# A change to a kernel

A Trainium2 kernel in Tile for eight cores. Each change is traced through the code before it is run; then its result is given, and at the end why.

## The inputs

From the reference program:

~~~python
kernel_name = 'mk_prb_d1_jaxref_r4_0938ef'
~~~

The reference program's inputs, by name, type and shape, before any split over the cores:

~~~text
L0_attn_x: bfloat16 [2, 4096, 256]
L0_attn_norm_w: bfloat16 [256]
L0_attn_in_proj_w: bfloat16 [1024, 256]
L0_attn_conv_w: bfloat16 [512, 1, 4]
L0_attn_conv_b: bfloat16 [512]
L0_attn_x_proj_w: bfloat16 [48, 512]
L0_attn_dt_proj_w: bfloat16 [512, 16]
L0_attn_dt_proj_b: bfloat16 [512]
L0_attn_A_log: bfloat16 [512, 16]
L0_attn_D_param: bfloat16 [512]
L0_attn_out_proj_w: bfloat16 [256, 512]
L0_ffn_gate_w: bfloat16 [8, 256]
L0_ffn_w1: bfloat16 [8, 512, 256]
L0_ffn_w2: bfloat16 [8, 256, 512]
L0_ffn_w3: bfloat16 [8, 512, 256]
~~~

## The kernel

This version passes the check below. Lines that stand in the diff are not repeated here, as marked.

~~~python
import contextlib
import numpy as np
import concourse.bass as bass
from concourse import mybir
G8 = [list(range(8))]
F32 = mybir.dt.float32
BF = mybir.dt.bfloat16
AL = mybir.AluOpType
AF = mybir.ActivationFunctionType
ET = mybir.EngineType
PSUM = bass.MemoryType.PSUM
DRAM = bass.MemoryType.DRAM
NCH = 4
K = 512
# ... lines 15 to 21 stand in the diff
    return {
        "L0_attn_conv_w": (q, None, None),
        "L0_attn_conv_b": (q,),
        "L0_attn_x_proj_w": (None, q),
        "L0_attn_dt_proj_w": (q, None),
        "L0_attn_dt_proj_b": (q,),
        "L0_attn_A_log": (q, None),
        "L0_attn_D_param": (q,),
        "L0_ffn_w1": (e, None, None),
        "L0_ffn_w2": (e, None, None),
        "L0_ffn_w3": (e, None, None),
    }
def kernel(tc, ins, outs):
    nc = tc.nc
    out = outs[0]
    I = {k.replace("L0_attn_", "").replace("L0_ffn_", ""): v for k, v in ins.items()}
    V, S, P, T = nc.vector, nc.scalar, nc.gpsimd, nc.tensor
    es = contextlib.ExitStack()
    with es:
        es.enter_context(tc.manual_schedule(engines={ET.PE, ET.Activation, ET.DVE, ET.Pool}))
        def pool(name, bufs, **kw):
            return es.enter_context(tc.tile_pool(name=name, bufs=bufs, **kw))
        cp = pool("const", 1)
        w1p = pool("work1", 1)
        wk = pool("work", 2)
        dram = pool("dram", 1, space=DRAM)
        psG = pool("psG", 3, space=PSUM)
        psB = pool("psB", 2, space=PSUM)
        psY = pool("psY", 1, space=PSUM)
        setup_stack = contextlib.ExitStack()
        sp = setup_stack.enter_context(tc.tile_pool(name="setup", bufs=1))
        def pg(shape, dt=F32):
            return psG.tile(shape, dt, name="pg", tag="pg")
        pid = nc.sync.partition_id()
        bt, qt = pid // 4, pid % 4
        bpe = T.partition_id() // 4
        def allgather(pairs):
            with tc.collective(replica_groups=G8, shared_outs=[p[0] for p in pairs], sems=1) as cc:
                (recv,) = cc.sems
                inc = 0
# ... lines 62 to 109 stand in the diff
        r1 = cp.tile([128, NCH, 2], F32, name="r1")
        E1, E2 = 1e-5, float(np.finfo(np.float32).eps)
        xst = {}
        xgs = {}
        def stats(c0, c1):
            for c in range(c0, c1):
                for b in range(2):
                    st = wk.tile([128, 6], F32, name="bst")
                    V.bn_stats(st[:], xo[:, c, b, :])
                    V.bn_aggr(mv[:, c, b, :], st[:])
            sl = slice(c0, c1)
            V.tensor_scalar(ssc[:, sl], mv[:, sl, :, 1], 1.0 + E2, E1 * E2, AL.mult, AL.add)
            V.tensor_scalar(r1[:, sl], mv[:, sl, :, 1], E1, None, AL.add)
            S.activation(ssc[:, sl], ssc[:, sl], AF.Sqrt)
            S.activation(r1[:, sl], r1[:, sl], AF.Sqrt)
            V.reciprocal(ssc[:, sl], ssc[:, sl])
            V.reciprocal(r1[:, sl], r1[:, sl])
        def xs_prep(c):
            xs = sp.tile([128, 2, 256], BF, name="xs")
            for b in range(2):
                V.tensor_scalar(xs[:, b, :], xo[:, c, b, :], mv[:, c, b, 0:1], ssc[:, c, b:b + 1], AL.subtract, AL.mult)
            ps = pg([128, 4, 128], BF)
            for b in range(2):
                for h in range(2):
                    T.transpose(ps[:, b * 2 + h, :], xs[:, b, h * 128:(h + 1) * 128], identb[:])
            t = cp.tile([128, 8, 64], BF, name=f"xst{c}")
            V.tensor_copy(t[:].rearrange("p (x a) k -> p x a k", a=2), ps[:].rearrange("p x (k a) -> p x a k", a=2))
            xst[c] = t
        def xs_gather(c):
            if c > 0:
                tail = w1p.tile([128, 8, 2], BF, name="tail")
                V.tensor_copy(tail[:], xgs[c - 1][:, :, K:K + 2])
            xg = w1p.tile([128, 8, 2 + K], BF, name="xg")
            if c == 0:
                V.memset(xg[:, :, 0:2], 0.0)
            else:
# ... lines 146 to 191 stand in the diff
            v = xgs[c][:].rearrange("p (b y) k -> p b y k", b=2)
# ... lines 193 to 199 stand in the diff
                for dlt in range(4):
                    s_, off = TAPS[a][dlt]
                    for h in range(2):
# ... lines 203 to 213 stand in the diff
            pat = "R p f -> S (R p) f"
            allgather([(g[i][:], sv[16 * i:16 * i + 16, :], pat, "repeat") for i in range(3)])
            D[c]["g"] = g
        def pre_z(c):
            sz = wk.tile([128, 2, K], BF, name="sz")
            for a in range(2):
                ps = pg([128, K])
                for h in range(2):
# ... lines 222 to 270 stand in the diff
            for s in range(SG):
# ... lines 272 to 312 stand in the diff
            if g == 0:
                d["y"] = [psY.tile([128, K], F32, name=f"y{a}") for a in range(2)]
                for a in range(2):
# ... lines 316 to 336 stand in the diff
            fin = w1p.tile([128, 2, 256], BF, name="fin")
            ps = pg([128, 2, 256])
# ... lines 339 to 348 stand in the diff
            d = D.setdefault(("m", c), {})
            dwb = w1p.tile([128, 8, 256], BF, name="dwb")
            nc.sync.dma_start(out=dwb[:], in_=dwd[:, c * 256:(c + 1) * 256].unsqueeze(0).broadcast_to([128, 8, 256]))
            d["dwb"] = dwb
            d["ym"] = psY.tile([128, 2, 256], F32, name="ym")
        def moe_y(c, e):
            d = D[("m", c)]
            for m in range(2):
# ... lines 357 to 485 stand in the diff
            for h in range(2):
                T.transpose(ps[:, h * 128:(h + 1) * 128], wo[:, h, q * 128:(q + 1) * 128], identb[:])
            V.tensor_copy(woT[:, q, :], ps[:])
        for c in range(2, NCH):
# ... lines 490 to 533 stand in the diff
~~~

## The check

Each version is built for the chip and then run in the instruction-level simulator with its race detector on. The run must end, and the outputs must be finite and agree with the reference within bounds. A version can fail by a data race, a semaphore race, a deadlock, NaN or inf, wrong values, a read of memory that it has not written, or a refusal by the build. The simulator fills memory that was never written with NaN and refuses most reads of bytes that still belong to an earlier tile. Tile gives a tile its slot at its first write; tiles of one tag take their slots in the order in which the code first writes them, while other ready work may be reordered; a deadlock over slots is found when the kernel is built. The race detector takes semaphore waits and drains, with what follows from them, as order. Queue order serves between TensorE's matmuls and transposes, except in the row-tile case below; on another engine it does not order a compute instruction's write after an earlier compute instruction's read, whatever the distance. It also counts as data races, when nothing orders them, two engines on one PSUM bank and 32-partition quadrant, reads included; two matmuls from different row tiles of one tiling mode into one bank and quadrant; and two Pool instructions in which different Q7 cores both read or both write the same 16 partitions, the cores being counted from each operand's start partition. A wait on an engine's compute instruction covers its earlier compute instructions. Most reads of SBUF or PSUM bytes last written under another tensor's name are refused, padding included.

## Change 1, to the kernel above

~~~diff
--- before.py
+++ after.py
@@ -15,7 +15,6 @@
 SG = 2
 NG = 16 // SG
 LOOK = 4
-BURST = 2
 def input_shard_spec():
     q = ("core_b", "hbm")
     e = ("core_a", "core_b", "hbm")
@@ -62,48 +61,58 @@
                 for o, i, pat, kind in pairs:
                     inc += cc.remote_dma_broadcast_einops(o, i, remote_sem=recv, **{kind: pat})
                 cc.wait_inc(recv, inc, acquire=[p[0] for p in pairs])
-        xo = cp.tile([128, NCH, 2, 256], BF, name="xo")
-        xsrc = I["x"].rearrange("b (c r p) d -> p r c b d", c=NCH, r=8)
-        for c in range(NCH):
-            nc.sync.dma_start(out=xo[:, c], in_=xsrc[:, bass.ds(pid, 1), c].rearrange("p o b d -> p (o b) d"))
         p_ = np.arange(128)
         msk = np.stack([(p_ // 64 == b).astype(np.float32) for b in range(2)])
         cst = np.concatenate([np.eye(128), (p_[:, None] % 16 == np.arange(16)[None, :])], axis=1).astype(np.float32)
         cstT = nc.inline_tensor(cst, name="cstT")
         mskT = nc.inline_tensor(msk, name="mskT")
+        xo = cp.tile([128, NCH, 2, 256], BF, name="xo")
+        xsrc = I["x"].rearrange("b (c r p) d -> p r c b d", c=NCH, r=8)
+        def ldx(c):
+            nc.sync.dma_start(out=xo[:, c], in_=xsrc[:, bass.ds(pid, 1), c].rearrange("p o b d -> p (o b) d"))
+        def load(shape, src, name, eng):
+            t = sp.tile(shape, BF, name=name)
+            eng.dma_start(out=t[:], in_=src)
+            return t
+        ldx(0)
         cstf = cp.tile([128, 144], F32, name="cstf")
         S.dma_start(out=cstf[:], in_=cstT[:])
         identf, self_ = cstf[:, 0:128], cstf[:, 128:144]
+        warm = cp.tile([1, 1], F32, name="warm")
+        V.memset(warm[:], 1.0)
+        S.activation(warm[:], warm[:], AF.Sqrt)
         wx = sp.tile([128, 2, 256], BF, name="wx")
         nc.sync.dma_start(out=wx[:, 0, :], in_=I["in_proj_w"][bass.ds(qt * 128, 128), :])
         nc.sync.dma_start(out=wx[:, 1, :], in_=I["in_proj_w"][bass.ds(qt * 128 + 512, 128), :])
-        mask = cp.tile([128, 1], F32, name="mask")
-        nc.sync.dma_start(out=mask[:], in_=mskT[bass.ds(bt, 1), :].rearrange("o p -> p o"))
-        def load(shape, src, name):
-            t = sp.tile(shape, BF, name=name)
-            S.dma_start(out=t[:], in_=src)
-            return t
+        convw_ = load([128, 4], I["conv_w"].rearrange("p o j -> p (o j)"), "convw_", S)
+        normw_ = load([128, 2], I["norm_w"].rearrange("(h p) -> p h", p=128), "normw_", S)
+        w1 = sp.tile([128, 4, 256], BF, name="w1")
+        w3 = sp.tile([128, 4, 256], BF, name="w3")
+        w2 = sp.tile([128, 2, 512], BF, name="w2")
+        wo = sp.tile([128, 2, 512], BF, name="wo")
+        nc.sync.dma_start(out=w1[:], in_=I["w1"].rearrange("o (i p) d -> p (o i) d", p=128))
+        for c in range(1, NCH):
+            ldx(c)
+        def late_loads():
+            r = {}
+            r["convb"] = load([128, 1], I["conv_b"].rearrange("(p o) -> p o", o=1), "convb_", S)
+            r["xpw"] = load([48, 128], I["x_proj_w"][:, :], "xpw", S)
+            r["dtw"] = load([128, 16], I["dt_proj_w"][:, :], "dtw", S)
+            r["gw"] = load([8, 256], I["gate_w"][:, :], "gw_", S)
+            S.dma_start(out=w3[:], in_=I["w3"].rearrange("o (i p) d -> p (o i) d", p=128))
+            nc.sync.dma_start(out=w2[:], in_=I["w2"].rearrange("o (h p) i -> p (o h) i", p=128))
+            mask = cp.tile([128, 1], F32, name="mask")
+            nc.sync.dma_start(out=mask[:], in_=mskT[bass.ds(bt, 1), :].rearrange("o p -> p o"))
+            r["mask"] = mask
+            r["dtb"] = load([128, 1], I["dt_proj_b"].rearrange("(p o) -> p o", o=1), "dtb_", nc.sync)
+            r["alog"] = load([128, 16], I["A_log"][:, :], "alog_", nc.sync)
+            r["dvec"] = load([128, 1], I["D_param"].rearrange("(p o) -> p o", o=1), "dvec_", nc.sync)
+            nc.sync.dma_start(out=wo[:], in_=I["out_proj_w"].rearrange("(h p) i -> p h i", p=128))
+            return r
         def tof32(t, shape, name):
             t2 = cp.tile(shape, F32, name=name)
             V.tensor_copy(t2[:], t[:])
             return t2
-        convw_ = load([128, 4], I["conv_w"].rearrange("p o j -> p (o j)"), "convw_")
-        convb_ = load([128, 1], I["conv_b"].rearrange("(p o) -> p o", o=1), "convb_")
-        normw_ = load([128, 2], I["norm_w"].rearrange("(h p) -> p h", p=128), "normw_")
-        xpw = load([48, 128], I["x_proj_w"][:, :], "xpw")
-        dtw = load([128, 16], I["dt_proj_w"][:, :], "dtw")
-        dtb_ = load([128, 1], I["dt_proj_b"].rearrange("(p o) -> p o", o=1), "dtb_")
-        alog_ = load([128, 16], I["A_log"][:, :], "alog_")
-        dvec_ = load([128, 1], I["D_param"].rearrange("(p o) -> p o", o=1), "dvec_")
-        gw_ = load([8, 256], I["gate_w"][:, :], "gw_")
-        w1 = sp.tile([128, 4, 256], BF, name="w1")
-        w3 = sp.tile([128, 4, 256], BF, name="w3")
-        w2 = sp.tile([128, 2, 512], BF, name="w2")
-        wo = sp.tile([128, 2, 512], BF, name="wo")
-        S.dma_start(out=w1[:], in_=I["w1"].rearrange("o (i p) d -> p (o i) d", p=128))
-        S.dma_start(out=w3[:], in_=I["w3"].rearrange("o (i p) d -> p (o i) d", p=128))
-        S.dma_start(out=w2[:], in_=I["w2"].rearrange("o (h p) i -> p (o h) i", p=128))
-        S.dma_start(out=wo[:], in_=I["out_proj_w"].rearrange("(h p) i -> p h i", p=128))
         identb = cp.tile([128, 128], BF, name="identb")
         mv = cp.tile([128, NCH, 2, 2], F32, name="mv")
         ssc = cp.tile([128, NCH, 2], F32, name="ssc")
@@ -146,46 +155,75 @@
                 V.tensor_copy(xg[:, :, 0:2], tail[:])
             allgather([(xg[:, :, 2:2 + K].rearrange("p x (r k) -> p x r k", r=8), xst[c][:], "R p x k -> S p x R k", "repeat")])
             xgs[c] = xg
+        V.tensor_copy(identb[:], identf)
         stats(0, 1)
-        V.tensor_copy(identb[:], identf)
+        L = late_loads()
+        mask = L["mask"]
         xs_prep(0)
         xs_gather(0)
         convw = tof32(convw_, [128, 4], "convw")
-        convb = tof32(convb_, [128, 1], "convb")
         normw = tof32(normw_, [128, 2], "normw")
         wxf = sp.tile([128, 5, 256], F32, name="wxf")
         for dlt in range(4):
             V.tensor_scalar(wxf[:, dlt, :], wx[:, 0, :], convw[:, 3 - dlt:4 - dlt], None, AL.mult)
-        V.tensor_copy(wxf[:, 4, :], wx[:, 1, :])
+        P.tensor_copy(wxf[:, 4, :], wx[:, 1, :])
         wT = cp.tile([128, 2, 5, 128], BF, name="wT")
-        for h in range(2):
-            for lo, hi in ((0, 4), (4, 5)):
+        for lo, hi in ((0, 4), (4, 5)):
+            for h in range(2):
                 ps = pg([128, 4, 128])
                 for k in range(lo, hi):
                     T.transpose(ps[:, k - lo, :], wxf[:, k, h * 128:(h + 1) * 128], identf)
                 V.tensor_scalar(wT[:, h, lo:hi, :], ps[:, :hi - lo, :], normw[:, h:h + 1], None, AL.mult)
         xpT = cp.tile([128, 48], BF, name="xpT")
         ps = pg([128, 48], BF)
-        T.transpose(ps[:], xpw[:], identb[:48, :48])
+        T.transpose(ps[:], L["xpw"][:], identb[:48, :48])
         V.tensor_copy(xpT[:], ps[:])
-        dtr = sp.tile([128, 8, 16], BF, name="dtr")
-        V.tensor_copy(dtr[:], dtw[:, None, :].broadcast_to([128, 8, 16]))
+        convb = tof32(L["convb"], [128, 1], "convb")
+        stats(1, NCH)
+        wst = sp.tile([128, 3072], BF, name="wst")
+        def wst13(n):
+            wsrc = (w1, w3)[n]
+            for h in range(2):
+                ps = pg([128, 512], BF)
+                for i in range(4):
+                    T.transpose(ps[:, i * 128:(i + 1) * 128], wsrc[:, i, h * 128:(h + 1) * 128], identb[:])
+                V.tensor_copy(wst[:, n * 1024 + h * 512:n * 1024 + (h + 1) * 512], ps[:])
+        def wst2():
+            for i2 in range(2):
+                ps = pg([128, 512], BF)
+                for i1 in range(2):
+                    i = i2 * 2 + i1
+                    for h in range(2):
+                        T.transpose(ps[:, i1 * 256 + h * 128:i1 * 256 + (h + 1) * 128], w2[:, h, i * 128:(i + 1) * 128], identb[:])
+                V.tensor_copy(wst[:, 2048 + i2 * 512:2048 + (i2 + 1) * 512], ps[:])
+        wall = cp.tile([128, 8, 3072], BF, name="wall")
+        def wall_gather(k3):
+            allgather([(wall[:, :, k3 * 1024:(k3 + 1) * 1024], wst[:, k3 * 1024:(k3 + 1) * 1024], "R p f -> S p R f", "repeat")])
+        wst13(0)
+        wall_gather(0)
+        def late_weights():
+            dtr = sp.tile([128, 8, 16], BF, name="dtr")
+            V.tensor_copy(dtr[:], L["dtw"][:, None, :].broadcast_to([128, 8, 16]))
+            ps = pg([128, 128], BF)
+            T.transpose(ps[:], dtr[:].rearrange("p a b -> p (a b)"), identb[:])
+            V.tensor_scalar(dtsel[:], ps[:], mask[:], None, AL.mult)
+            V.memset(bsel[:], 0.0)
+            V.tensor_scalar(bsel[:, 0, 0:16], self_, mask[:], None, AL.mult)
+            V.tensor_scalar(bsel[:, 1, 32:48], self_, mask[:], None, AL.mult)
+            V.tensor_copy(dtb[:], L["dtb"][:])
+            V.tensor_copy(dvec[:], L["dvec"][:])
+            V.tensor_scalar(diagD[:], identf, dvec[:], None, AL.mult)
+            V.memset(ones16[:], 1.0)
+            V.memset(carry[:], 0.0)
+            V.tensor_copy(alog[:], L["alog"][:])
         dtsel = cp.tile([128, 128], BF, name="dtsel")
-        ps = pg([128, 128], BF)
-        T.transpose(ps[:], dtr[:].rearrange("p a b -> p (a b)"), identb[:])
-        V.tensor_scalar(dtsel[:], ps[:], mask[:], None, AL.mult)
-        bsel = cp.tile([128, 16], BF, name="bsel")
-        V.tensor_scalar(bsel[:], self_, mask[:], None, AL.mult)
-        dtb = tof32(dtb_, [128, 1], "dtb")
-        dvec = tof32(dvec_, [128, 1], "dvec")
+        bsel = cp.tile([128, 2, 48], BF, name="bsel")
+        dtb = cp.tile([128, 1], F32, name="dtb")
+        dvec = cp.tile([128, 1], F32, name="dvec")
         diagD = cp.tile([128, 128], BF, name="diagD")
-        V.tensor_scalar(diagD[:], identf, dvec[:], None, AL.mult)
         ones16 = cp.tile([16, 128], BF, name="ones16")
-        V.memset(ones16[:], 1.0)
         carry = cp.tile([128, 16], BF, name="carry")
-        V.memset(carry[:], 0.0)
-        alog = tof32(alog_, [128, 16], "alog")
-        stats(1, NCH)
+        alog = cp.tile([128, 16], F32, name="alog")
         D = {}
         TAPS = [[(0, 0), (1, -1), (0, -1), (1, -2)], [(1, 0), (0, 0), (1, -1), (0, -1)]]
         def xrhs(c, h, a, off):
@@ -193,7 +231,7 @@
             return v[:, bass.ds(bpe, 1), h * 2 + a, 2 + off:2 + off + K].rearrange("p o k -> p (o k)")
         def pre_u(c):
             u = wk.tile([128, 2, K], BF, name="u")
-            stage = w1p.tile([48, 2, K], BF, name="stage")
+            D[c] = dict(u=u)
             for a in range(2):
                 ps = pg([128, K])
                 n = 0
@@ -203,11 +241,16 @@
                         T.matmul(ps[:], wT[:, h, dlt, :], xrhs(c, h, s_, off), start=(n == 0), stop=(n == 7))
                         n += 1
                 S.activation(u[:, a, :], ps[:], AF.Silu, bias=convb[:])
+        def pre_x(c):
+            stage = w1p.tile([48, 2, K], BF, name="stage")
             for a in range(2):
                 ps = pg([48, K])
-                T.matmul(ps[:], xpT[:], u[:, a, :], start=True, stop=True)
-                V.tensor_copy(stage[:, a, :], ps[:])
-            D[c] = dict(u=u, stage=stage)
+                T.matmul(ps[:], xpT[:], D[c]["u"][:, a, :], start=True, stop=True)
+                if a == 0:
+                    V.tensor_copy(stage[:, a, :], ps[:])
+                else:
+                    S.copy(stage[:, a, :], ps[:])
+            D[c]["stage"] = stage
         def pre_g(c):
             sv = D[c]["stage"][:].rearrange("p a k -> p (a k)")
             g = [w1p.tile([128, 2 * K], BF, name=n) for n in ("dtg", "Bg", "Cg")]
@@ -222,49 +265,57 @@
                     T.matmul(ps[:], wT[:, h, 4, :], xrhs(c, h, a, 0), start=(h == 0), stop=(h == 1))
                 S.activation(sz[:, a, :], ps[:], AF.Silu)
             D[c]["sz"] = sz
-        def pre_d(c):
+        def pre_dt(c):
             d = D[c]
-            dtg, Bg, Cg = d["g"]
-            bs = w1p.tile([16, 2, K], BF, name="bs")
-            cs = w1p.tile([16, 2, K], BF, name="cs")
-            scr = dram.tile([2, 16, 2 * K], BF, name=f"scr{c}")
-            for i, (src, dst) in enumerate(((Bg, bs), (Cg, cs))):
-                for a in range(2):
-                    ps = pg([16, K])
-                    T.matmul(ps[:], bsel[:], src[:, a * K:(a + 1) * K], start=True, stop=True)
-                    V.tensor_copy(dst[:, a, :], ps[:])
-                nc.sync.dma_start(out=scr[i], in_=dst[:].rearrange("p a k -> p (a k)"))
             delta = wk.tile([128, 2, K], F32, name="delta")
             for a in range(2):
                 ps = pg([128, K])
-                T.matmul(ps[:], dtsel[:], dtg[:, a * K:(a + 1) * K], start=True, stop=True)
+                T.matmul(ps[:], dtsel[:], d["g"][0][:, a * K:(a + 1) * K], start=True, stop=True)
                 S.activation(delta[:, a, :], ps[:], AF.Softplus, bias=dtb[:])
             d01 = wk.tile([128, K], F32, name="d01")
             P.tensor_tensor(d01[:], delta[:, 0, :], delta[:, 1, :], AL.add)
+            d.update(delta=delta, d01=d01)
+        def pre_bc(c):
+            d = D[c]
+            sb = w1p.tile([48, 2, K], BF, name="sb")
+            scr = dram.tile([2, 16, 2 * K], BF, name=f"scr{c}")
+            for a in range(2):
+                ps = pg([48, K])
+                for i in range(2):
+                    T.matmul(ps[:], bsel[:, i, :], d["g"][1 + i][:, a * K:(a + 1) * K], start=(i == 0), stop=(i == 1))
+                V.tensor_copy(sb[:, a, :], ps[:])
+            for i in range(2):
+                nc.sync.dma_start(out=scr[i], in_=sb[32 * i:32 * i + 16].rearrange("p a k -> p (a k)"))
+            d.update(sb=sb, scr=scr)
+        def pre_w(c):
+            d = D[c]
             w = wk.tile([128, 2, K], BF, name="w")
-            V.tensor_tensor(w[:], delta[:], d["u"][:], AL.mult)
+            V.tensor_tensor(w[:], d["delta"][:], d["u"][:], AL.mult)
             bc = w1p.tile([16, K], BF, name="bc")
-            V.tensor_tensor(bc[:], bs[:, 0, :], cs[:, 0, :], AL.mult)
+            V.tensor_tensor(bc[:], d["sb"][0:16, 0, :], d["sb"][32:48, 0, :], AL.mult)
             ps = pg([128, K])
             T.matmul(ps[:], ones16[:], bc[:], start=True, stop=True)
             t1 = wk.tile([128, K], BF, name="t1")
             V.tensor_tensor(t1[:], ps[:], w[:, 0, :], AL.mult)
-            d.update(scr=scr, delta=delta, d01=d01, w=w, t1=t1)
+            d.update(w=w, t1=t1)
         R = {}
-        def ld(G):
-            c, g = divmod(G, NG)
-            r = R.setdefault(G, {})
-            for i, n in enumerate(("Bb", "Cb")):
-                t = wk.tile([128, SG, 2, K], BF, name=n)
-                nc.sync.dma_start(
-                    out=t[:].rearrange("p s a k -> p (s a k)"),
-                    in_=D[c]["scr"][i, g * SG:(g + 1) * SG, :].rearrange("s t -> (s t)").unsqueeze(0).broadcast_to([128, SG * 2 * K]))
-                r[n] = t
-        def stA(G):
-            if G >= NCH * NG or "a01" in R.get(G, {}):
+        def ld(G, i):
+            if G >= NT or D.get(G // NG, {}).get("scr") is None or (i, G) in R:
                 return
             c, g = divmod(G, NG)
-            r = R.setdefault(G, {})
+            t = wk.tile([128, SG, 2, K], BF, name=("Bb", "Cb")[i])
+            nc.sync.dma_start(
+                out=t[:].rearrange("p s a k -> p (s a k)"),
+                in_=D[c]["scr"][i, g * SG:(g + 1) * SG, :].rearrange("s t -> (s t)").unsqueeze(0).broadcast_to([128, SG * 2 * K]))
+            R[(i, G)] = t
+        nextA = [0]
+        def fillA(G, n):
+            while n and nextA[0] < NT and nextA[0] <= G + LOOK and "d01" in D.get(nextA[0] // NG, {}):
+                stA(nextA[0])
+                nextA[0] += 1
+                n -= 1
+        def stA(G):
+            c, g = divmod(G, NG)
             d = D[c]
             a01 = wl.tile([128, SG, 2, K], BF, name="a01")
             ap = wl.tile([128, SG, K], F32, name="ap")
@@ -272,41 +323,42 @@
                 sc = negA[:, g * SG + s:g * SG + s + 1]
                 S.activation(a01[:, s, :, :], d["delta"][:], AF.Exp, scale=sc)
                 S.activation(ap[:, s, :], d["d01"][:], AF.Exp, scale=sc)
-            r.update(a01=a01, ap=ap)
+            R[G] = dict(a01=a01, ap=ap)
         def stB(G):
-            if G >= NCH * NG:
-                return
             c, g = divmod(G, NG)
-            ld(G)
+            ld(G, 0)
             r = R[G]
-            d = D[c]
             b = w1p.tile([128, SG, 2, K], BF, name="b")
-            V.tensor_tensor(b[:], d["w"][:, None, :, :].broadcast_to([128, SG, 2, K]), r["Bb"][:], AL.mult)
+            V.tensor_tensor(b[:], D[c]["w"][:, None, :, :].broadcast_to([128, SG, 2, K]), R[(0, G)][:], AL.mult)
             pp = w1p.tile([128, SG, K], BF, name="pp")
             V.tensor_tensor(pp[:], r["a01"][:, :, 1, :], b[:, :, 0, :], AL.mult)
-            r["pb"] = []
-            for s in range(SG):
-                pb = psB.tile([128, K], F32, name="pb")
-                T.matmul(pb[:], identb[:], b[:, s, 1, :], start=True, stop=False)
-                T.matmul(pb[:], identb[:], pp[:, s, :], start=False, stop=True)
-                r["pb"].append(pb)
-        def stC(G):
-            c, g = divmod(G, NG)
+            r.update(b=b, pp=pp, pb=[])
+        def stBp(G, s):
+            r = R[G]
+            pb = psB.tile([128, K], F32, name="pb")
+            T.matmul(pb[:], identb[:], r["b"][:, s, 1, :], start=True, stop=False)
+            T.matmul(pb[:], identb[:], r["pp"][:, s, :], start=False, stop=True)
+            r["pb"].append(pb)
+        def stC(G, s):
+            g = G % NG
             r = R[G]
             s0 = g * SG
-            H = wk.tile([128, SG, 2 + K], BF, name="H")
-            P.tensor_copy(H[:, :, 1], carry[:, s0:s0 + SG])
-            for s in range(SG):
-                V.tensor_tensor_scan(H[:, s, 2:2 + K], r["ap"][:, s, :], r["pb"][s][:], carry[:, s0 + s:s0 + s + 1], AL.mult, AL.add)
+            if s == 0:
+                r["H"] = wk.tile([128, SG, 2 + K], BF, name="H")
+                P.tensor_copy(r["H"][:, :, 1], carry[:, s0:s0 + SG])
+            V.tensor_tensor_scan(r["H"][:, s, 2:2 + K], r["ap"][:, s, :], r["pb"][s][:], carry[:, s0 + s:s0 + s + 1], AL.mult, AL.add)
+        def stD(G):
+            g = G % NG
+            r = R[G]
+            H = r["H"]
+            s0 = g * SG
             g5 = wk.tile([128, SG, K], BF, name="g5")
             P.tensor_tensor(g5[:], r["a01"][:, :, 0, :], H[:, :, 1:1 + K], AL.mult)
             P.tensor_copy(carry[:, s0:s0 + SG], H[:, :, 1 + K])
             q1 = wk.tile([128, SG, K], BF, name="q1")
-            P.tensor_tensor(q1[:], H[:, :, 2:2 + K], r["Cb"][:, :, 1, :], AL.mult)
+            P.tensor_tensor(q1[:], H[:, :, 2:2 + K], R[(1, G)][:, :, 1, :], AL.mult)
             r.update(g5=g5, q1=q1)
         def stE(G):
-            if G < 0:
-                return
             c, g = divmod(G, NG)
             r = R[G]
             d = D[c]
@@ -316,21 +368,21 @@
                     T.matmul(d["y"][a][:], diagD[:], d["u"][:, a, :], start=True, stop=False)
                 T.matmul(d["y"][0][:], identb[:], d["t1"][:], start=False, stop=False)
             q0 = wk.tile([128, SG, K], BF, name="q0")
-            V.tensor_tensor(q0[:], r["g5"][:], r["Cb"][:, :, 0, :], AL.mult)
-            for a, q in ((0, q0), (1, r["q1"])):
+            V.tensor_tensor(q0[:], r["g5"][:], R[(1, G)][:, :, 0, :], AL.mult)
+            for a, q in ((1, r["q1"]), (0, q0)):
                 for s in range(SG):
                     T.matmul(d["y"][a][:], identb[:], q[:, s, :], start=False, stop=(g == NG - 1 and s == SG - 1))
-            if g == NG - 1:
-                finish(c)
         def finish(c):
             d = D[c]
             ys = w1p.tile([128, 8, 64, 2], BF, name="ys")
-            for a in range(2):
+            for a in (1, 0):
                 V.tensor_tensor(ys[:, :, :, a], d["y"][a][:].rearrange("p (r k) -> p r k", r=8),
                                 d["sz"][:, a, :].rearrange("p (r k) -> p r k", r=8), AL.mult)
+            d["ys"] = ys
+        def finish_x(c):
             yr = w1p.tile([128, 8, 128], BF, name="yr")
-            allgather([(yr[:], ys[:].rearrange("p r k a -> p r (k a)"), "R p S f -> S p R f", "rearrange")])
-            d["yr"] = yr
+            allgather([(yr[:], D[c]["ys"][:].rearrange("p r k a -> p r (k a)"), "R p S f -> S p R f", "rearrange")])
+            D[c]["yr"] = yr
         def finish2(c):
             d = D[c]
             yr = d["yr"]
@@ -339,10 +391,12 @@
             for b in range(2):
                 for q in range(4):
                     T.matmul(ps[:, b, :], yr[:, 4 * b + q, :], woT[:, q, :], start=(q == 0), stop=(q == 3))
-            V.tensor_tensor(fin[:], ps[:], d["fb"][:], AL.add)
+            V.tensor_tensor(fin[:], ps[:], D[("fb", c)][:], AL.add)
             fa = dram.tile([8, 128, 512], BF, name=f"fa{c}")
             allgather([(fa[:].rearrange("r p f -> p r f"), fin[:].rearrange("p b d -> p (b d)"), "R p f -> S p R f", "repeat")])
-            fav = fa[:].rearrange("r p (b d) -> (r p) b d", b=2)
+            d["fa"] = fa
+        def store(c):
+            fav = D[c]["fa"][:].rearrange("r p (b d) -> (r p) b d", b=2)
             for b in range(2):
                 nc.sync.dma_start(out=out[b, c * 1024:(c + 1) * 1024, :], in_=fav[:, b, :])
         def moe_begin(c):
@@ -357,129 +411,165 @@
                 for i in range(4):
                     T.matmul(d["ym"][:, m, :], d["act"][e][:, i, m * 128:(m + 1) * 128], wall[:, e, 2048 + i * 256:2048 + (i + 1) * 256],
                              start=(e == 0 and m == 0 and i == 0), stop=(e == 7 and m == 1 and i == 3), skip_group_check=True)
-        def moe_unit(c, n):
+        def moe_x3(c, e):
+            d = D[("m", c)]
+            x3 = wk.tile([128, 2, 256], BF, name="x3")
+            P.tensor_tensor(x3[:], xTb[:, :, c * 256:(c + 1) * 256], d["dwb"][:, e, :].unsqueeze(1).broadcast_to([128, 2, 256]), AL.mult)
+            d[("x3", e)] = x3
+        def moe_h(n_):
+            c, n = divmod(n_, 16)
+            if n == 0:
+                moe_begin(c)
+                moe_x3(c, 0)
             d = D[("m", c)]
             e, i2 = divmod(n, 2)
-            xt = xTb[:, :, c * 256:(c + 1) * 256]
             if i2 == 0:
-                x3 = wk.tile([128, 2, 256], BF, name="x3")
-                V.tensor_tensor(x3[:], xt, d["dwb"][:, e, :].unsqueeze(1).broadcast_to([128, 2, 256]), AL.mult)
-                d["x3"] = x3
-                d.setdefault("act", {})[e] = wk.tile([128, 4, 256], BF, name="act")
+                d.setdefault("act", {})[e] = wk.tile([128, 4, 256], BF, name="act", bufs=3)
             ps1 = pg([128, 2, 256])
             ps3 = pg([128, 2, 256])
-            for ps, wo_, xx in ((ps1, 0, xt), (ps3, 1024, d["x3"][:])):
+            for ps, wo_, xx in ((ps1, 0, xTb[:, :, c * 256:(c + 1) * 256]), (ps3, 1024, d[("x3", e)][:])):
                 for ii in range(2):
                     i = i2 * 2 + ii
                     for h in range(2):
                         col = wo_ + h * 512 + i * 128
                         T.matmul(ps[:, ii, :], wall[:, e, col:col + 128], xx[:, h, :], start=(h == 0), stop=(h == 1))
-            sl = wk.tile([128, 2, 256], BF, name="sl")
+            sl = wk.tile([128, 2, 256], BF, name="sl", bufs=4)
             S.activation(sl[:], ps1[:], AF.Silu)
-            V.tensor_tensor(d["act"][e][:, i2 * 2:i2 * 2 + 2, :], ps3[:], sl[:], AL.mult)
-            if n % 2 == 0 and n > 0:
-                moe_y(c, e - 1)
-        def moe_end(c):
+            h3 = None
+            if n % 2 == 1:
+                h3 = wk.tile([128, 2, 256], BF, name="h3")
+                S.copy(h3[:], ps3[:])
+            d[("u", n)] = (sl, h3, ps3)
+            if i2 == 1 and e < 7:
+                moe_x3(c, e + 1)
+        def moe_m(n_):
+            c, n = divmod(n_, 16)
             d = D[("m", c)]
-            moe_y(c, 7)
-            fb = w1p.tile([128, 2, 256], F32, name="fb")
-            for b in range(2):
-                V.tensor_scalar(fb[:, b, :], xo[:, c, b, :], mv[:, c, b, 0:1], r1[:, c, b:b + 1], AL.subtract, AL.mult)
-            V.tensor_tensor(fb[:], fb[:], xo[:, c], AL.add)
-            V.tensor_tensor(fb[:], fb[:], d["ym"][:], AL.add)
-            D[c]["fb"] = fb
-        pre_u(0)
-        pre_g(0)
-        pre_z(0)
+            e, i2 = divmod(n, 2)
+            sl, h3, ps3 = d[("u", n)]
+            V.tensor_tensor(d["act"][e][:, i2 * 2:i2 * 2 + 2, :], (h3 if h3 is not None else ps3)[:], sl[:], AL.mult)
+        def moe_o(n_):
+            c, n = divmod(n_, 16)
+            if n % 2 == 1:
+                moe_y(c, n // 2)
+            if n == 15:
+                d = D[("m", c)]
+                fb = w1p.tile([128, 2, 256], F32, name="fb")
+                for b in range(2):
+                    P.tensor_scalar(fb[:, b, :], xo[:, c, b, :], mv[:, c, b, 0:1], r1[:, c, b:b + 1], AL.subtract, AL.mult)
+                P.tensor_tensor(fb[:], fb[:], xo[:, c], AL.add)
+                V.tensor_tensor(fb[:], fb[:], d["ym"][:], AL.add)
+                D[("fb", c)] = fb
+        cur = {"h": 0, "m": 0, "o": 0}
+        def units_h(k):
+            for _ in range(k):
+                if cur["h"] < 16 * NCH:
+                    moe_h(cur["h"])
+                    cur["h"] += 1
+        def units_m(lag):
+            while cur["m"] < cur["h"] - lag:
+                moe_m(cur["m"])
+                cur["m"] += 1
+        def units_o(lag):
+            while cur["o"] < cur["m"] - lag:
+                moe_o(cur["o"])
+                cur["o"] += 1
+        NT = NCH * NG
+        gT = sp.tile([128, 2, 8], F32, name="gT")
         gw = sp.tile([8, 256], F32, name="gw")
-        V.tensor_copy(gw[:], gw_[:])
-        gT = sp.tile([128, 2, 8], F32, name="gT")
+        V.tensor_copy(gw[:], L["gw"][:])
         ps = pg([128, 2, 8])
         for h in range(2):
             T.transpose(ps[:, h, :], gw[:, h * 128:(h + 1) * 128], identf[:8, :8])
         V.tensor_copy(gT[:], ps[:])
-        wst = sp.tile([128, 3072], BF, name="wst")
-        for n, wsrc in ((0, w1), (1, w3)):
-            for h in range(2):
-                ps = pg([128, 512], BF)
-                for i in range(4):
-                    T.transpose(ps[:, i * 128:(i + 1) * 128], wsrc[:, i, h * 128:(h + 1) * 128], identb[:])
-                V.tensor_copy(wst[:, n * 1024 + h * 512:n * 1024 + (h + 1) * 512], ps[:])
-        for i2 in range(2):
-            ps = pg([128, 512], BF)
-            for i1 in range(2):
-                i = i2 * 2 + i1
-                for h in range(2):
-                    T.transpose(ps[:, i1 * 256 + h * 128:i1 * 256 + (h + 1) * 128], w2[:, h, i * 128:(i + 1) * 128], identb[:])
-            V.tensor_copy(wst[:, 2048 + i2 * 512:2048 + (i2 + 1) * 512], ps[:])
-        wall = cp.tile([128, 8, 3072], BF, name="wall")
-        negA = cp.tile([128, 16], F32, name="negA")
-        pre_d(0)
-        S.activation(negA[:], alog[:], AF.Exp)
-        V.tensor_scalar(negA[:], negA[:], -1.0, None, AL.mult)
+        xnf = {}
+        for m in range(8):
+            c, b = divmod(m, 2)
+            xnf[m] = sp.tile([128, 256], F32, name=f"xnf{m % 4}")
+            if m < 4:
+                P.tensor_scalar(xnf[m][:], xo[:, c, b, :], mv[:, c, b, 0:1], r1[:, c, b:b + 1], AL.subtract, AL.mult)
+        wst13(1)
+        wst2()
+        pre_u(0)
+        pre_x(0)
+        pre_g(0)
+        pre_z(0)
         xs_prep(1)
-        xs_gather(1)
-        for k3 in range(3):
-            allgather([(wall[:, :, k3 * 1024:(k3 + 1) * 1024], wst[:, k3 * 1024:(k3 + 1) * 1024], "R p f -> S p R f", "repeat")])
+        late_weights()
         xTb = cp.tile([128, 2, 1024], BF, name="xTb")
         lg = cp.tile([128, 8, 8], F32, name="lg")
         for m in range(8):
             c, b = divmod(m, 2)
-            xnf = sp.tile([128, 256], F32, name="xnf")
-            V.tensor_scalar(xnf[:], xo[:, c, b, :], mv[:, c, b, 0:1], r1[:, c, b:b + 1], AL.subtract, AL.mult)
+            if m >= 4:
+                P.tensor_scalar(xnf[m][:], xo[:, c, b, :], mv[:, c, b, 0:1], r1[:, c, b:b + 1], AL.subtract, AL.mult)
             ps = pg([128, 2, 128])
             for h in range(2):
-                T.transpose(ps[:, h, :], xnf[:, h * 128:(h + 1) * 128], identf)
-            xTf = sp.tile([128, 2, 128], F32, name="xTf")
-            V.tensor_copy(xTf[:], ps[:])
-            V.tensor_copy(xTb[:, :, m * 128:(m + 1) * 128], xTf[:])
+                T.transpose(ps[:, h, :], xnf[m][:, h * 128:(h + 1) * 128], identf)
+            xTf = wk.tile([128, 2, 128], F32, name="h3")
+            S.copy(xTf[:], ps[:])
+            V.tensor_copy(xTb[:, :, m * 128:(m + 1) * 128], ps[:])
             ps = pg([128, 8])
             for h in range(2):
                 T.matmul(ps[:], xTf[:, h, :], gT[:, h, :], start=(h == 0), stop=(h == 1))
             V.tensor_copy(lg[:, m, :], ps[:])
-        t8 = sp.tile([128, 8, 8], F32, name="t8")
-        for m in range(8):
-            V.max(t8[:, m, :], lg[:, m, :])
-        ab = sp.tile([128, 8, 8], F32, name="ab")
-        V.tensor_scalar(ab[:], lg[:], -1.0, None, AL.mult)
-        V.tensor_tensor(ab[:], ab[:], lg[:], AL.max)
-        eq1 = sp.tile([128, 8, 8], F32, name="eq1")
-        dw = sp.tile([128, 8, 8], F32, name="dw")
-        for k in range(2):
-            tk = t8[:, :, k:k + 1].broadcast_to([128, 8, 8])
-            df = sp.tile([128, 8, 8], F32, name=f"df{k}")
-            fm = sp.tile([128, 8, 8], F32, name=f"fm{k}")
-            ex = sp.tile([128, 8, 8], F32, name=f"ex{k}")
-            sm = sp.tile([128, 8], F32, name=f"sm{k}")
-            V.tensor_tensor(df[:], lg[:], tk, AL.subtract)
-            V.tensor_tensor(fm[:], ab[:], tk, AL.max)
-            V.tensor_scalar(fm[:], fm[:], -0.02, None, AL.mult)
-            V.tensor_tensor(fm[:], df[:], fm[:], AL.is_ge)
-            if k == 1:
-                ne = sp.tile([128, 8, 8], F32, name="ne")
-                V.tensor_scalar(ne[:], eq1[:], -1.0, 1.0, AL.mult, AL.add)
-                V.tensor_tensor(fm[:], fm[:], ne[:], AL.mult)
-                V.tensor_scalar(df[:], df[:], 0.0, None, AL.min)
-            S.activation(ex[:], df[:], AF.Exp)
-            V.tensor_tensor(ex[:], ex[:], fm[:], AL.mult)
-            V.reduce_sum(sm[:], ex[:], axis=mybir.AxisListType.X)
-            V.reciprocal(sm[:], sm[:])
-            eq = eq1 if k == 0 else sp.tile([128, 8, 8], F32, name="eq2")
-            V.tensor_tensor(eq[:], lg[:], tk, AL.is_equal)
-            sb = sm[:].unsqueeze(2).broadcast_to([128, 8, 8])
-            if k == 0:
-                V.tensor_tensor(dw[:], eq[:], sb, AL.mult)
-            else:
-                V.tensor_tensor(ex[:], eq[:], sb, AL.mult)
-                V.tensor_tensor(dw[:], dw[:], ex[:], AL.add)
-        dwT = sp.tile([8, 1024], BF, name="dwT")
-        for m4 in range(2):
-            ps = pg([8, 512])
-            for m in range(4):
-                T.transpose(ps[:, m * 128:(m + 1) * 128], dw[:, m4 * 4 + m, :], identf)
-            V.tensor_copy(dwT[:, m4 * 512:(m4 + 1) * 512], ps[:])
-        dwd = dram.tile([8, 1024], BF, name="dwd")
-        nc.sync.dma_start(out=dwd[:], in_=dwT[:])
+        pre_dt(0)
+        negA = cp.tile([128, 16], F32, name="negA")
+        S.activation(negA[:], alog[:], AF.Exp)
+        pre_bc(0)
+        V.tensor_scalar(negA[:], negA[:], -1.0, None, AL.mult)
+        ld(0, 0)
+        ld(0, 1)
+        xs_gather(1)
+        pre_w(0)
+        ld(1, 0)
+        wall_gather(1)
+        wall_gather(2)
+        def router():
+            t8 = sp.tile([128, 8, 8], F32, name="t8")
+            for m in range(8):
+                V.max(t8[:, m, :], lg[:, m, :])
+            ab = sp.tile([128, 8, 8], F32, name="ab")
+            V.tensor_scalar(ab[:], lg[:], -1.0, None, AL.mult)
+            V.tensor_tensor(ab[:], ab[:], lg[:], AL.max)
+            eq1 = sp.tile([128, 8, 8], F32, name="eq1")
+            dw = sp.tile([128, 8, 8], F32, name="dw")
+            for k in range(2):
+                tk = t8[:, :, k:k + 1].broadcast_to([128, 8, 8])
+                df = sp.tile([128, 8, 8], F32, name=f"df{k}")
+                fm = sp.tile([128, 8, 8], F32, name=f"fm{k}")
+                ex = sp.tile([128, 8, 8], F32, name=f"ex{k}")
+                sm = sp.tile([128, 8], F32, name=f"sm{k}")
+                V.tensor_tensor(df[:], lg[:], tk, AL.subtract)
+                V.tensor_tensor(fm[:], ab[:], tk, AL.max)
+                V.tensor_scalar(fm[:], fm[:], -0.02, None, AL.mult)
+                V.tensor_tensor(fm[:], df[:], fm[:], AL.is_ge)
+                if k == 1:
+                    ne = sp.tile([128, 8, 8], F32, name="ne")
+                    V.tensor_scalar(ne[:], eq1[:], -1.0, 1.0, AL.mult, AL.add)
+                    V.tensor_tensor(fm[:], fm[:], ne[:], AL.mult)
+                    V.tensor_scalar(df[:], df[:], 0.0, None, AL.min)
+                S.activation(ex[:], df[:], AF.Exp)
+                V.tensor_tensor(ex[:], ex[:], fm[:], AL.mult)
+                V.reduce_sum(sm[:], ex[:], axis=mybir.AxisListType.X)
+                V.reciprocal(sm[:], sm[:])
+                eq = eq1 if k == 0 else sp.tile([128, 8, 8], F32, name="eq2")
+                V.tensor_tensor(eq[:], lg[:], tk, AL.is_equal)
+                sb = sm[:].unsqueeze(2).broadcast_to([128, 8, 8])
+                if k == 0:
+                    V.tensor_tensor(dw[:], eq[:], sb, AL.mult)
+                else:
+                    V.tensor_tensor(ex[:], eq[:], sb, AL.mult)
+                    V.tensor_tensor(dw[:], dw[:], ex[:], AL.add)
+            dwT = sp.tile([8, 1024], BF, name="dwT")
+            for m4 in range(2):
+                ps = pg([8, 512])
+                for m in range(4):
+                    T.transpose(ps[:, m * 128:(m + 1) * 128], dw[:, m4 * 4 + m, :], identf)
+                V.tensor_copy(dwT[:, m4 * 512:(m4 + 1) * 512], ps[:])
+            dwd = dram.tile([8, 1024], BF, name="dwd")
+            nc.sync.dma_start(out=dwd[:], in_=dwT[:])
+            return dwd
+        dwd = router()
         woT = cp.tile([128, 4, 256], BF, name="woT")
         for q in range(4):
             ps = pg([128, 256], BF)
@@ -490,44 +580,64 @@
             xs_prep(c)
         setup_stack.close()
         wl = pool("look", LOOK, reuse_waits="tile")
-        NT = NCH * NG
-        stA(0)
-        stA(1)
+        UN = [[0, 0, 3, 0, 4, 4, 3, 0], [3, 3, 2, 0, 3, 4, 3, 0], [2, 3, 2, 0, 3, 4, 2, 0], [3, 3, 2, 0, 3, 3, 2, 0]]
+        AN = [2, 2, 2, 2, 0, 0, 2, 2]
+        fillA(-1, 2)
         stB(0)
-        def step(G, look=2):
+        stBp(0, 0)
+        stBp(0, 1)
+        for G in range(NT):
             c, g = divmod(G, NG)
-            if look:
-                if (G + look) // NG == c or (G + look) // NG in D and "delta" in D[(G + look) // NG]:
-                    stA(G + look)
-            stB(G + 1)
-            stC(G)
-            stE(G - 1)
-            if g == 1 and c > 0:
+            nx = c + 1 < NCH
+            k = UN[c][g]
+            ld(G + 2, 0)
+            ld(G + 1, 1)
+            if g == 0 and nx:
+                pre_u(c + 1)
+            if G + 1 < NT:
+                stB(G + 1)
+            units_o(0)
+            k1 = (k + 1) // 2
+            units_h(k1)
+            stC(G, 0)
+            units_m(1)
+            if G + 1 < NT:
+                stBp(G + 1, 0)
+            units_h(k - k1)
+            units_m(1)
+            stC(G, 1)
+            stD(G)
+            if G + 1 < NT:
+                stBp(G + 1, 1)
+            if g == 1 and nx:
+                pre_g(c + 1)
+            if g == 2 and nx:
+                pre_z(c + 1)
+                pre_dt(c + 1)
+            if G > 0:
+                stE(G - 1)
+            if g == 0 and nx:
+                pre_x(c + 1)
+            if g == 0 and c > 0:
+                finish(c - 1)
+                finish_x(c - 1)
+            if AN[g] and (c or g >= 3 or True):
+                fillA(G, AN[g])
+            if not (k and UN[c][(g + 1) % NG]):
+                units_m(0)
+                units_o(0)
+            if g == 2 and nx:
+                pre_bc(c + 1)
+            if g == 3 and nx:
+                pre_w(c + 1)
+            if g == 3 and c > 0:
                 finish2(c - 1)
-        for c in range(NCH):
-            for g in range(NG):
-                G = c * NG + g
-                if g == BURST:
-                    for L in range(2, LOOK):
-                        stA(G + L - 1)
-                    if c + 1 < NCH:
-                        pre_u(c + 1)
-                        pre_g(c + 1)
-                        pre_z(c + 1)
-                    moe_begin(c)
-                    for n in range(6):
-                        moe_unit(c, n)
-                    step(G, 0)
-                elif g == BURST + 1:
-                    for n in range(6, 16):
-                        moe_unit(c, n)
-                    moe_end(c)
-                    if c + 1 < NCH:
-                        pre_d(c + 1)
-                    if c + 2 < NCH:
-                        xs_gather(c + 2)
-                    step(G, 2)
-                else:
-                    step(G, 2)
+            if g == 5 and c > 0:
+                store(c - 1)
+            if g == 4 and c + 2 < NCH:
+                xs_gather(c + 2)
         stE(NT - 1)
+        finish(NCH - 1)
+        finish_x(NCH - 1)
         finish2(NCH - 1)
+        store(NCH - 1)
~~~

### Trace

1. The hunks in order.
 - Constants: `BURST` goes.
 - Loads: order and issuing queue change; `late_loads()` holds late ones; `warm` is new.
 - Setup: `stats(1, NCH)`, `wst13`, `wall_gather` and `late_weights` move; `bsel` becomes [128,2,48].
 - `pre_u` splits off `pre_x`. `pre_d` splits into `pre_dt`, `pre_bc`, `pre_w`, where `sb` [48,2,K] replaces `bs` and `cs`.
 - `ld(G, i)` loads Bb and Cb apart; `fillA` paces `stA`; `stBp`, `stC(G, s)` and `stD` split the steps.
 - `finish` splits into `finish`, `finish_x`, and `store` splits off `finish2`.
 - The expert unit becomes `moe_h`, `moe_m`, `moe_o`; `act` has bufs 3, `sl` 4, `h3` is new.
 - Router setup: four `xnf` tags, and `xTf` takes tag `h3`.
 - Main loop: tables `UN`, `AN`.

2. Names before first use. `late_weights` names `dtsel`, `bsel`, `dtb`, `carry`, which are assigned below its definition but before its call. `NT` is set before `ld(0, 0)`. `woT`, `wl` and `dwd` exist before the loop. `negA` is written before `fillA(-1, 2)`. Each weight in `L` is loaded before its reader. No reader runs ahead of its writer.

3. `bsel` and `sb`. The memset zeroes all of `bsel`, then columns 0:16 of row 0 and 32:48 of row 1 are set. The two accumulating matmuls put B at partitions 0..15 and C at 32..47 of a [48,K] bank, with zeros at 16..31. Every partition of `sb` is written. The stores take `sb[32 * i:32 * i + 16]`, which matches.

4. Is `V.tensor_tensor(bc[:], sb[0:16..], sb[32:48..])` legal? Its two SBUF inputs start in quadrants 0 and 1. The Trainium skill's VectorE page gives a hang rule for this and says that the compiler back end refuses such a `tensor_tensor`. Tile accepts the form and makes endangered later Vector instructions wait, and there is no critical section here. The hang closes; a refusal by a stricter back end stays a residual risk.

5. PSUM tag `pg`, 3 slots. An even unit's `ps3` lives until `moe_m`. At c=0, g=4, k=4: h goes 3 to 7 and m stops at 6, so `ps3(6)` is held. At g=5, `units_h(2)` runs units 7 and 8. Unit 7 fills the other two slots; Silu and `S.copy` to `h3` free them at once. Unit 8 takes both, and `ps3(6)` and `ps3(8)` are held with one slot free. `units_m(1)` then drains 6 and 7. At g=2, `pre_z` and `pre_dt` run with at most one `ps3` held. Slots come from a pool of free ones, so two remain. No demand for a fourth arises.

6. `sl`, `h3`, `act`. Undrained units reach 3 (carry 1 plus k1 of 2): `sl` needs 3 of 4, `h3` at most 2 of 2. For `act`, at `units_o(0)` o equals m, say M; the step's last `moe_m` is at most M+4. First writing `act(e)` at 2e ≤ M+4 needs output 2e-5 ≤ M-1 done, which holds.

7. Unit totals: the rows of `UN` sum to 14, 18, 16, 16, which is 64 = 16·NCH. Is `fb` (one slot) ready and free? Unit 15 runs at c=1 g=0; its `moe_o` is at g=1, before `finish2(0)` at g=3. Unit 31 runs at c=1 g=6, after that. Unit 47 is at c=2 g=6, after `finish2(1)`; unit 63 at c=3 g=6. `ym(1)` is first written by the `moe_o` of unit 17, after the `fb` add of unit 15. `dwb(c+1)` follows every `x3(c, e)`. The order holds.

8. Lookahead. `fillA(-1, 2)` gives 0 and 1; G=0 gives 2, 3; G=1 gives 4, 5; G=2 gives 6; G=3 gives 7; G=6 gives 8, 9; G=7 gives 10, 11. `stB(8)` at G=7 has its tiles. `a01(G+4)` reuses `a01(G)` after `stD(G)`, its last reader. `delta(1)` exists from g=2.

9. Bb: `ld(G+2, 0)` follows `stB(G)`, so two slots do. Cb: `ld(G+1, 1)` needs the slot of Cb(G-1), read by `stE(G-1)` later in the step. Does that lock up? The load is on sync, outside the manual engines, and its first reader is `stD(G+1)`; `stE(G-1)` does not need it. The load waits and proceeds.

10. psB: `stBp(G+1, s)` follows `stC(G, s)`; two slots suffice. `b` and `pp`, one slot each: `stB(G+1)` follows `stBp(G, 1)`. `g5` and `q1`: `stE(G-1)` frees them before `stD(G+1)`. `y`: `finish(c-1)` at g=0 follows `stE` of group 7 and precedes the next chunk's start matmul at g=1. `xg(c+2)` at g=4 follows `pre_u(c+1)` and `pre_z(c+1)`. `pre_g(c+1)` follows all readers of the old `g`.

11. `S.copy(xTf)` and `V.tensor_copy(xTb)` both read one PSUM bank. Tile serializes two engines on a bank within one tensor, so these two reads are ordered. `xnf[4]` is first written after the transposes of `xnf[0]`.

12. Space, in bytes rounded to 32. const 68,704; work1 36,928; work 63,616 + 6,144 + 4,096 = 73,856; look 2·4,096·4 = 32,768. The sum is 212,256 against about 208 KiB. During setup, 33,120 replaces 32,768: 212,608. Both fit, narrowly.

13. Pool operands are SBUF throughout, and the new `fb` steps on Pool leave the `ym` add to Vector. The riskiest new access is the two-quadrant read of `sb`, closed by Tile's waits for that form; next is the held `ps3`, closed by the free third slot. The forecast is a pass, with a build refusal as the main alternative.

Verdict before the run: it passes the check (chance of passing: 75 in 100).

### Result

The version passed the check.

## Why change 1 passed

A near version deadlocked:

~~~text
concourse.bass_interp.DeadlockException: Deadlock detected!
Tile dwb_1376 (needed by I-1377, InstDMACopy from kernel.py::405) is waiting for a slot of tag 'dwb' (without tag= or offset=, a tile's tag is its name) of pool 'work1' (bufs=1); all of that tag's slots are held by dwb_788.
Tile Cb_1054 (needed by I-1055, InstDMACopy from kernel.py::307) is waiting for a slot of tag 'Cb' (without tag= or offset=, a tile's tag is its name) of pool 'work' (bufs=2); all of that tag's slots are held by Cb_896, Cb_948.
[cut]
~~~

From that version to this one:

~~~diff
--- before.py
+++ after.py
@@ -425,5 +425,5 @@
             e, i2 = divmod(n, 2)
             if i2 == 0:
-                d.setdefault("act", {})[e] = wk.tile([128, 4, 256], BF, name="act")
+                d.setdefault("act", {})[e] = wk.tile([128, 4, 256], BF, name="act", bufs=3)
             ps1 = pg([128, 2, 256])
             ps3 = pg([128, 2, 256])
@@ -434,5 +434,5 @@
                         col = wo_ + h * 512 + i * 128
                         T.matmul(ps[:, ii, :], wall[:, e, col:col + 128], xx[:, h, :], start=(h == 0), stop=(h == 1))
-            sl = wk.tile([128, 2, 256], BF, name="sl")
+            sl = wk.tile([128, 2, 256], BF, name="sl", bufs=4)
             S.activation(sl[:], ps1[:], AF.Silu)
             h3 = None
@@ -597,17 +597,17 @@
             if G + 1 < NT:
                 stB(G + 1)
+            units_o(0)
             k1 = (k + 1) // 2
             units_h(k1)
             stC(G, 0)
-            units_m(2)
+            units_m(1)
             if G + 1 < NT:
                 stBp(G + 1, 0)
             units_h(k - k1)
-            units_m(2)
+            units_m(1)
             stC(G, 1)
             stD(G)
             if G + 1 < NT:
                 stBp(G + 1, 1)
-            units_o(1)
             if g == 1 and nx:
                 pre_g(c + 1)
@@ -622,8 +622,8 @@
                 finish(c - 1)
                 finish_x(c - 1)
-            units_m(1 if k else 0)
             if AN[g] and (c or g >= 3 or True):
                 fillA(G, AN[g])
-            if not k:
+            if not (k and UN[c][(g + 1) % NG]):
+                units_m(0)
                 units_o(0)
             if g == 2 and nx:
~~~

The place most easily broken is the slot of tag `act`.

In the near version, with the default 2 slots, step G=5 starts at h=7, m=6, o=4. `units_h` takes h to 11, and the second `units_m(2)` reaches unit 8, whose `moe_m` first writes `act` for e=4. That slot is freed by `moe_y(c, 2)`, issued for unit 5 in `units_o(1)`. On TensorE this stands behind `stBp(G + 1, 1)`, which needs the `pb` slot that `stC(G, 1)` frees. On VectorE `stC(G, 1)` stands behind the blocked `moe_m`. That closes a cycle.

In the passing version `units_o(0)` runs before `units_h(k1)`. At G=5 it has already issued the output of unit 5, and `bufs=3` makes e=4 need only e=1, read by unit 3's output.

The message names `dwb` and `Cb`, not `act`. These are likely loads stuck behind the cycle: the next chunk's `dwb` comes at unit 16, and `ld(G + 1, 1)` needs `stE(G - 1)`, issued after the blocked instructions. The ids fit this: counted from the code, step G=3 adds 52 tiles and instructions between one `Cb` and the next, as from 896 to 948. The waiting `Cb_1054` is then group 6's, asked for at G=5, and its slot is freed by `stE(4)`, which that step does not reach. The `act` tile itself is not in the part of the message shown.

The rule, from the code: a slot's freeing reader must not be queued behind work that waits on the slot's new writer.

The trace in hindsight. The forecast was right. Step 6 decided it: 2e ≤ M+4 gives 2e-5 ≤ M-1, so three `act` slots suffice after `units_o(0)`. It did not spell out the VectorE, TensorE and `pb` cycle that a late output would close; step 10 gave the `pb` half. The byte totals of step 12 recount to 212,256 and 212,608 against about 208 KiB, and the unit counts of step 7 to 64. The result settles the open doubt of step 4, a build refusal of the two-quadrant `bc` multiply, and the narrow space of step 12. Both concern the build and simulator only; the chip was not run.

To carry over. When software pipelining delays a consumer, run the counters by hand to the fullest step, and for each tile tag check that the read freeing its slot is issued before any work that, on its engine, waits behind the slot's next writer.
